# A change to a kernel

A Trainium2 kernel in raw Bass. Each change is traced through the code before it is run; then its result is given, and at the end why.

## The inputs

From the reference program:

~~~python
kernel_name = 'mk_xattn_ffn_d4_seqx_r8_519a21'
~~~

The reference program's inputs, by name, type and shape:

~~~text
x: float32 [32, 64, 128]
ctx_1024: float32 [32, 64, 128]
itok_SxS2_0_2016: int32 [64, 64]
L0_xattn_q_w: float32 [128, 128]
L0_xattn_q_b: float32 [128]
L0_xattn_k_w: float32 [128, 128]
L0_xattn_k_b: float32 [128]
L0_xattn_v_w: float32 [128, 128]
L0_xattn_v_b: float32 [128]
L0_xattn_o_w: float32 [128, 128]
L0_xattn_o_b: float32 [128]
L0_ffn_Wr: float32 [128, 8]
L0_ffn_W1: float32 [8, 128, 512]
L0_ffn_W2: float32 [8, 512, 128]
L1_xattn_w_q: float32 [128, 128]
L1_xattn_b_q: float32 [128]
L1_xattn_w_k: float32 [128, 128]
L1_xattn_b_k: float32 [128]
L1_xattn_w_v: float32 [128, 128]
L1_xattn_b_v: float32 [128]
L1_xattn_w_o: float32 [128, 128]
L1_xattn_b_o: float32 [128]
L1_ffn_ln_gamma: float32 [128]
L1_ffn_ln_beta: float32 [128]
L1_ffn_Wr: float32 [8, 128]
L1_ffn_W12: float32 [8, 1024, 128]
L1_ffn_W3: float32 [8, 128, 512]
L2_xattn_igate_w: float32 [8, 384]
L2_xattn_igate_b: float32 [8]
L2_xattn_fgate_w: float32 [8, 384]
L2_xattn_fgate_b: float32 [8]
L2_xattn_rpe: float32 [2017, 128]
L2_xattn_ln_w: float32 [128]
L2_xattn_ln_b: float32 [128]
L2_ffn_w_gate: float32 [128, 8]
L2_ffn_w1: float32 [8, 128, 256]
L2_ffn_w3: float32 [8, 128, 256]
L2_ffn_w2: float32 [8, 256, 128]
L3_xattn_Wq: float32 [128, 128]
L3_xattn_bq: float32 [128]
L3_xattn_Wk: float32 [128, 128]
L3_xattn_bk: float32 [128]
L3_xattn_Wv: float32 [128, 128]
L3_xattn_bv: float32 [128]
L3_xattn_Wo: float32 [128, 128]
L3_xattn_bo: float32 [128]
L3_ffn_router_w: float32 [16, 128]
L3_ffn_correction_bias: float32 [16]
L3_ffn_gate_w: float32 [16, 128, 32]
L3_ffn_up_w: float32 [16, 128, 32]
L3_ffn_down_w: float32 [16, 32, 128]
L3_ffn_shared_gate_w: float32 [256, 128]
L3_ffn_shared_up_w: float32 [256, 128]
L3_ffn_shared_down_w: float32 [128, 256]
~~~

## The kernel

This version passes the check below. Parts that the changes do not touch are left out, as marked.

~~~python
from contextlib import ExitStack, contextmanager
import numpy as np
import concourse.bass as bass
from concourse import mybir
F32 = mybir.dt.float32
BF16 = mybir.dt.bfloat16
ALU = mybir.AluOpType
ACT = mybir.ActivationFunctionType
AX = mybir.AxisListType
P = 128
D = 128
S = 64
NT = 16
H = 16
DH = D // H
# ... lines 16 to 21 stand in the diff
    parts = []
    def add(name, a):
        a = np.asarray(a, np.float32).reshape(P, -1)
        start = sum(x.shape[1] for x in parts)
        CONST_COLS[name] = (start, start + a.shape[1])
        parts.append(a)
    add("ident", np.eye(P))
    add("ones", np.ones((P, P)))
    add("tri", p[:, None] <= p[None, :])
    seq = p // S
    add("tri_seq", (p[:, None] <= p[None, :]) & (seq[:, None] == seq[None, :]))
    add("causal", np.where(np.arange(S)[None, :] <= (p % S)[:, None], 0.0, NEG))
    add("head_mask", ((p % S) // DH)[:, None] == np.arange(HG)[None, :])
    add("pair_mask", (p // S)[:, None] == np.arange(2)[None, :])
    half = DH // 2
    freqs = (1.0 / np.float32(10000.0) ** (np.arange(half, dtype=np.float32) / np.float32(half))).astype(np.float32)
    dim = (p % DH)
    ang = (np.arange(S, dtype=np.float32)[None, :] * freqs[dim % half][:, None]).astype(np.float32)
    cos, sin = np.cos(ang), np.sin(ang) * np.where(dim < half, -1.0, 1.0)[:, None]
    add("rope", np.stack([cos, cos, sin, sin, cos, cos, sin, sin], 1))
# ... lines 42 to 47 stand in the diff
    for q in range(4):
        for e in range(4):
            r[4 * q + e, q, 32 * e:32 * e + 32] = 1
    add("spread", r)
    return np.concatenate(parts, 1)
CONSTS = host_constants()
def alloc(nc, stack, sems=None):
    def sb(name, shape, dt=F32):
        return stack.enter_context(nc.sbuf_tensor(name, shape, dt))
    def ps(name, shape, dt=F32):
        return stack.enter_context(nc.psum_tensor(name, shape, dt))
    def sem(name):
        if sems is None:
            return stack.enter_context(nc.semaphore(name))
        sems.append(nc.alloc_semaphore(name))
        return sems[-1]
    return sb, ps, sem
@contextmanager
def stage(nc):
    sems = []
    with ExitStack() as stack:
        yield stack, sems
    nc.clear_and_free_semaphores(sems)
    nc.all_engine_barrier()
def pipeline(eng, body, first, last, peel=4):
    head = 6 if last > NT + 2 else peel
    tail = NT if (NT - head) % 2 == 0 else NT - 1
    for i in range(first, head):
        body(i, i % 2, i)
# ... lines 77 to 81 left out
def norm_stats(nc, stack, sems, tag, x):
    sb, ps, sem = alloc(nc, stack, sems)
    stats = sb(f"{tag}_stats", [P, NT, 6])
    mv = sb(f"{tag}_mv", [P, NT, 2])
    std = sb(f"{tag}_std", [P, NT])
    rstd = sb(f"{tag}_rstd", [P, NT])
    stats_ready, mv_ready = sem(f"{tag}_stats_ready"), sem(f"{tag}_mv_ready")
    std_ready, rstd_ready = sem(f"{tag}_std_ready"), sem(f"{tag}_rstd_ready")
    def on_vector(dve):
        for t in range(NT):
            nc.vector.bn_stats(stats[:, t, :], x[:, t, :]).then_inc(stats_ready, 1)
        for t in range(NT):
            dve.wait_ge(stats_ready, t + 1)
            nc.vector.bn_aggr(mv[:, t, :], stats[:, t, :]).then_inc(mv_ready, 1)
        dve.wait_ge(mv_ready, NT)
        nc.vector.tensor_scalar(std[:], mv[:, :, 1], 1e-5, None, ALU.add).then_inc(mv_ready, 1)
        dve.wait_ge(std_ready, 1)
        nc.vector.reciprocal(rstd[:], std[:]).then_inc(rstd_ready, 1)
# ... lines 100 to 104 left out
def attention(nc, tag, g, weights, cols, vcol, orow, rope):
    with stage(nc) as (stack, sems):
        sb, ps, sem = alloc(nc, stack, sems)
        x, ctxT, c, ident = g["x"], g["ctxT"], g["c"], g["c"]("ident")
        ones_row = c("ones")[0:1, :]
        wq, wqr, wk, wkr, wv, wo = weights
        mv, rstd, stats_on_vector, stats_on_scalar = norm_stats(nc, stack, sems, tag, x)
        scale = float(DH) ** -0.5
        xn = sb(f"{tag}_xn", [P, 2, D])
# ... lines 114 to 130 left out
        ps_t = ps(f"{tag}_ps_t", [P, G, 512])
# ... lines 132 to 134 left out
        ps_y = ps(f"{tag}_ps_y", [P, 512])
        V, XT, OT, O = ps_mix[:, 0:2 * D], ps_mix[:, 256:384], ps_mix[:, 384:512], ps_o[:, 0:288]
# ... lines 137 to 140 left out
        s = {n: sem(f"{tag}_{n}") for n in names}
        def live(edge, t):
            return edge is None or 0 <= t < NT
        with nc.Block() as block:
            @block.vector
            def _(dve):
                nc.vector.tensor_copy(vcols[:], vcol.broadcast_to([P, P])).then_inc(s["cleared"], 1)
# ... lines 148 to 212 left out
                    nc.vector.tensor_tensor(xt, ps_y[:, 0:D], xt, ALU.add).then_inc(s["x_ready"], 1)
# ... lines 214 to 301 left out
            def _(pe):
                pe.wait_ge(s["cleared"], 6)
# ... lines 304 to 306 left out
                def project(t, u, edge):
# ... lines 308 to 316 left out
                    for w, is_key in ((wq, False), (wqr, False), (wk, True), (wkr, True)):
                        if w is None:
                            continue
                        for k in range(G):
                            for b in range(2):
                                rhs = ctx2[:, u, b, 0] if is_key else xnT[:, u, S * b:S * b + S]
                                mm = nc.tensor.matmul(ps_qk[S * b:S * b + S, n, :], w[:, S * k:S * k + S], rhs,
                                                      start=True, stop=True)
                            n += 1
                    mm.then_inc(s["qk_ready"], 1)
# ... lines 327 to 337 left out
                def prob_transpose(t, u, edge):
                    for k in range(G):
# ... lines 340 to 342 left out
                        flat = pr[:, u, k].rearrange("p h k -> p (h k)")
                        for a in range(4):
                            mm = nc.tensor.transpose(ps_t[:, k, P * a:P * a + P], flat[:, P * a:P * a + P], ident)
                        mm.then_inc(s["pT_ready"], 1)
                def mix(i, u, edge):
                    if edge is None or i >= 1:
                        pe.wait_ge(s["mix_taken"], 4 * i)
                    mm = None
                    if live(edge, i - 2):
                        for b in range(2):
                            mm = nc.tensor.matmul(V[:, b * D:b * D + D], ctx2[:, u, b].rearrange("p a k -> p (a k)"),
                                                  wv, start=True, stop=True)
                    if live(edge, i):
                        pe.wait_ge(s["xn_ready"], i + 1)
                        mm = nc.tensor.transpose(XT, xn[:, u, :], ident)
                    if live(edge, i - 4):
                        pe.wait_ge(s["on_ready"], 2 * (i - 4) + 2)
                        mm = nc.tensor.transpose(OT, o[:, u, :], ident)
                    if mm is None:
                        pe.sem_inc(s["mix_ready"], 1)
                    else:
                        mm.then_inc(s["mix_ready"], 1)
                def weigh(t, u, edge):
# ... lines 366 to 368 left out
                    for a in range(H // 2):
                        mm = nc.tensor.matmul(O[:, 36 * a:36 * a + 36], prT[:, u, a, :],
                                              vb[:, u, a].rearrange("p b h d -> p (b h d)"), start=True, stop=True)
                    mm.then_inc(s["o_ready"], 1)
                def out_project(t, u, edge):
                    pe.wait_ge(s["mix_taken"], 4 * t + 20)
                    if edge is None or t >= 1:
                        pe.wait_ge(s["x_ready"], t)
                    else:
                        pe.wait_ge(s["ybias_ready"], 1)
                    nc.tensor.matmul(ps_y[:, 0:D], oT[:, u, :], wo, start=True, stop=True).then_inc(s["y_ready"], 1)
                def body(i, u, edge):
                    if live(edge, i - 1):
                        project(i - 1, 1 - u, edge)
                    if live(edge, i - 2):
                        scores(i - 2, u, edge, 0)
                    if live(edge, i - 3):
                        prob_transpose(i - 3, 1 - u, edge)
                    if live(edge, i - 2):
                        scores(i - 2, u, edge, 1)
                    mix(i, u, edge)
                    if live(edge, i - 3):
                        weigh(i - 3, 1 - u, edge)
                    if live(edge, i - 4):
                        out_project(i - 4, u, edge)
                pipeline(pe, body, 0, NT + 4)
class Steps:
    def __init__(self, eng, sem):
        self.eng, self.sem, self.n = eng, sem, 0
    def then(self, instruction):
# ... lines 399 to 404 stand in the diff
        x, c, ident = g["x"], g["c"], g["c"]("ident")
        E, E8 = n_route, NT * n_route
        again = kind == "capacity2"
        silu = kind != "capacity1"
        grouped = kind == "grouped"
        mv, rstd, stats_on_vector, stats_on_scalar = norm_stats(nc, stack, sems, tag, x)
        xn = sb(f"{tag}_xn", [P, NT, D])
        if again:
            mv2, rstd2, stats2_on_vector, stats2_on_scalar = norm_stats(nc, stack, sems, tag + "_again", xn)
        xT = sb(f"{tag}_xT", [P, NT * P])
        hT = sb(f"{tag}_hT", [P, 2, nf, 512])
        sg = sb(f"{tag}_sg", [P, 2, 512])
        lg = sb(f"{tag}_lg", [P, NT, E])
        gate = sb(f"{tag}_gate", [P, NT, E])
        W = [sb(f"{tag}_work{i}", [P, NT, E]) for i in range(6)]
        M = [sb(f"{tag}_max{i}", [P, NT]) for i in range(5)]
        grp = [sb(f"{tag}_grp{i}", [P, NT, 4]) for i in range(4)] if grouped else None
        gateT = spare[0:E, 0:NT * P] if grouped else None
        ps_g = ps(f"{tag}_ps_g", [P, 2, 512])
        ps_u = ps(f"{tag}_ps_u", [P, 2, 512])
        ps_y = ps(f"{tag}_ps_y", [P, 2, 512])
        ps_t = ps(f"{tag}_ps_t", [P, 512])
        ps_r = ps(f"{tag}_ps_r", [P, 512])
        names = ("xn_ready", "xT_ps_ready", "xT_ready", "logits_ready", "step", "exp_in", "exp_out", "sel_ready",
                 "ranks_ready", "gate_ready", "gateT_ps_ready", "gateT_ready", "dropped_ready",
                 "g_ready", "u_ready", "act_ready", "h_ready", "y_ready", "x_ready", "c_ready", "prod_ready")
        s = {n: sem(f"{tag}_{n}") for n in names}
        with nc.Block() as block:
            @block.vector
            def _(dve):
                step = Steps(dve, s["step"])
                stats_on_vector(dve)
                for t in range(NT):
                    nc.vector.tensor_scalar(xn[:, t, :], x[:, t, :], mv[:, t, 0:1], rstd[:, t:t + 1],
                                            ALU.subtract, ALU.mult).then_inc(s["xn_ready"], 1)
                if again:
                    dve.wait_ge(s["xn_ready"], NT)
                    stats2_on_vector(dve)
                    for t in range(NT):
                        nc.vector.tensor_scalar(xn[:, t, :], xn[:, t, :], mv2[:, t, 0:1], rstd2[:, t:t + 1],
                                                ALU.subtract, ALU.mult).then_inc(s["xn_ready"], 1)
                dve.wait_ge(s["logits_ready"], 1)
                logits = ps_r[:, 0:E8].rearrange("p (t e) -> p t e", e=E)
                full = [P, NT, E]
                def over(m, like=full):
                    return m.unsqueeze(2).broadcast_to(like)
                def tt(out, a, b, op):
                    step.then(nc.vector.tensor_tensor(out, a, b, op))
                def ts(out, a, s1, s2, op0, op1=ALU.bypass):
                    step.then(nc.vector.tensor_scalar(out, a, s1, s2, op0, op1))
                def red(out, a, op=ALU.max):
                    step.then(nc.vector.tensor_reduce(out, a, AX.X, op))
                def first_of_max(values, m, first, tmp, down, shape=full):
                    red(m, values)
                    tt(first, values, over(m, shape), ALU.is_equal)
                    tt(first, first, down, ALU.mult)
                    red(tmp, first)
                    tt(first, first, over(tmp, shape), ALU.is_equal)
                down = c(f"down{E}").unsqueeze(1).broadcast_to(full)
# ... lines 464 to 467 left out
                def ask_exp(n):
                    nc.vector.tensor_copy(W[5][:], W[4][:]).then_inc(s["exp_in"], 1)
                    dve.wait_ge(s["exp_out"], n)
                if kind in ("capacity1", "capacity2"):
# ... lines 472 to 485 left out
                    nc.vector.tensor_copy(W[1][:], W[0][:]).then_inc(s["sel_ready"], 1)
                    dve.wait_ge(s["ranks_ready"], 1)
# ... lines 488 to 686 left out
                    nc.tensor.matmul(ps_r[:, E8:2 * E8], c("tri"), sel, start=True, stop=True)
                    nc.tensor.matmul(ps_r[:, 2 * E8:3 * E8], c("ones"), sel, start=True, stop=True
                                     ).then_inc(s["ranks_ready"], 1)
# ... lines 690 to 723 left out
                def down(b, e):
                    n = b * n_exp + e
                    if silu:
                        pe.wait_ge(s["h_ready"], nf * (n + 1))
                    else:
                        pe.wait_ge(s["h_ready"], nf // 2 * (n + 1))
                        pe.wait_ge(s["act_ready"], nf // 2 * (n + 1))
                    if not (isinstance(n, int) and n < 2):
                        pe.wait_ge(s["x_ready"], 4 * (n - 1))
                    par = (b if n_exp == 1 else e) % 2
                    for k in range(4):
                        for f in range(nf):
                            mm = nc.tensor.matmul(ps_y[:, par, P * k:P * k + P], hT[:, par, f, P * k:P * k + P],
                                                  w_down(e, f), start=f == 0, stop=f == nf - 1)
                    mm.then_inc(s["y_ready"], 1)
# ... lines 739 to 747 left out
    def turn(b, first):
        for e in range(n_exp):
            ahead(b, e)
            if behind is not None and not (first and e == 0):
                behind(*((b, e - 1) if e else (b - 1, n_exp - 1)))
# ... lines 753 to 757 left out
def mlstm(nc, g, a, weights_free_arena, gate_w, gate_row, ln_w, ln_b):
    NH, C = 8, 16
    with stage(nc) as (stack, sems):
        sb, ps, sem = alloc(nc, stack, sems)
        x, ctxT, c, ident = g["x"], g["ctxT"], g["c"], g["c"]("ident")
        arena = weights_free_arena
        mv, rstd, stats_on_vector, stats_on_scalar = norm_stats(nc, stack, sems, "l2a", x)
# ... lines 765 to 769 left out
        xn = sb("l2a_xn", [P, 2, D])
        xT = sb("l2a_xT", [P, 2, P])
        hops = sb("l2a_hops", [P, 32], mybir.dt.int32)
        RING = 4
# ... lines 774 to 790 left out
        ps_g = ps("l2a_ps_g", [P, 512])
# ... lines 792 to 799 left out
        rows_in = [sem(f"l2a_rows_in{k}") for k in range(RING)]
        tile_in = [sem(f"l2a_tile_in{k}") for k in range(2)]
        scratch = nc.dram_tensor("max_scratch", (2, NT, NH, S), F32).ap()
        with nc.Block() as block:
            @block.sync
            def _(sp):
                sp.dma_start(hops[:], a["hops"]).then_inc(s["hops_ready"], 16)
                sp.wait_ge(s["maxT_ready"], 2)
                sp.dma_start(scratch.rearrange("b t h s -> (t h) b s"),
                             maxT[:].rearrange("p (b s) -> p b s", b=2)).then_inc(s["max_stored"], 16)
                sp.wait_ge(s["max_stored"], 16)
                def body(t, u, edge):
                    if edge is None or t >= 2:
                        sp.wait_ge(s["m1_ready"], t - 1)
                        sp.wait_ge(s["vb_ready"], t - 1)
                    for b in range(2):
                        src = scratch[b, bass.ds(t, 1)].rearrange("a h s -> a (h s)").broadcast_to([S, NH * S])
                        sp.dma_start(mb[S * b:S * b + S, u, :], src).then_inc(tile_in[u], 16)
                    sp.dma_start(ctx_t[:, u, :], a["ctx"][:, bass.ds(t, 1), :].rearrange("p a d -> p (a d)")
                                 ).then_inc(tile_in[u], 16)
                pipeline(sp, body, 0, NT)
# ... lines 821 to 867 left out
                    nc.gpsimd.tensor_tensor(xt, xt, y, ALU.add).then_inc(s["x_ready"], 1)
                def body(i, u, edge):
                    if edge is None or i < NT:
                        mask_max(i, u, edge)
                    if edge is None or 1 <= i < NT + 1:
                        weights(i - 1, 1 - u, edge)
                    if edge is None or 3 <= i:
                        finish(i - 3, 1 - u, edge)
                pipeline(pool, body, 0, NT + 3)
            @block.vector
            def _(dve):
                step = Steps(dve, s["step"])
# ... lines 880 to 912 left out
                    nc.vector.tensor_tensor_scan(maxT[:, S * b:S * b + S], c("ones")[:, 0:S],
                                                 ps_c[:, P + S * b:P + S * b + S], -3.0e38, ALU.mult, ALU.max
                                                 ).then_inc(s["maxT_ready"], 1)
# ... lines 916 to 935 left out
                def head_norm(t, u, edge):
                    n = [0]
                    def then(ins):
                        n[0] += 1
                        ins.then_inc(s["chain"], 1)
                        dve.wait_ge(s["chain"], 5 * t + n[0])
                    dve.wait_ge(s["o_ready"], t + 1)
                    dve.wait_ge(s["abs_ready"], t + 1)
                    O = ps_k[:, u, 0:NH * (C + 1)].rearrange("p (h c) -> p h c", h=NH)
# ... lines 945 to 963 left out
                def body(i, u, edge):
                    if edge is None or i < NT:
                        scores(i, u, edge)
                    if edge is None or 2 <= i < NT + 2:
                        head_norm(i - 2, u, edge)
                pipeline(dve, body, 0, NT + 2)
            @block.scalar
            def _(act):
# ... lines 972 to 983 left out
                nc.scalar.activation(floor_[:], floor_[:], ACT.Exp, scale=-1.0).then_inc(s["act_out"], 1)
                for j in range(16):
# ... lines 986 to 988 left out
                    nc.scalar.copy(pe_T[:, j % 2, :], ps_a[:, j % 2, 0:4 * S]).then_inc(s["peT_ready"], 1)
# ... lines 990 to 993 left out
                def body(i, u, edge):
                    if edge is None or i < NT:
                        act.wait_ge(s["m2_ready"], i + 1)
                        nc.scalar.activation(dt[:, u], dt[:, u], ACT.Exp, scale=-1.0).then_inc(s["exp_ready"], 1)
                    if edge is None or 2 <= i < NT + 2:
                        act.wait_ge(s["o_ready"], i - 1)
                        if edge is None or i >= 4:
                            act.wait_ge(s["x_head"], i - 3)
                        else:
                            act.wait_ge(s["gates_done"], 1)
                        O = ps_k[:, u, 0:NH * (C + 1)].rearrange("p (h c) -> p h c", h=NH)
                        nc.scalar.activation(absum[:, u, :], O[:, :, C], ACT.Abs).then_inc(s["abs_ready"], 1)
                pipeline(act, body, 0, NT + 2)
            @block.tensor
            def _(pe):
                pe.wait_ge(s["w_ready"], 1)
                def gate_mm(t):
                    pe.wait_ge(s["xT_ready"], t + 1)
                    dst = ps_g[:, 16 * t:16 * t + 16]
# ... lines 1013 to 1015 left out
                for t in range(NT):
                    pe.wait_ge(s["xn_ready"], t + 1)
                    if t >= 2:
                        pe.wait_ge(s["q_ready"], 2 * (t - 1))
                    nc.tensor.transpose(ps_x[:, t % 2, 0:P], xn[:, t % 2, :], ident).then_inc(s["xT_ps_ready"], 1)
# ... lines 1021 to 1030 left out
                nc.tensor.transpose(ps_c[:, 2 * P:3 * P], maxT[:], ident).then_inc(s["max_ps_ready"], 1)
                pe.wait_ge(s["q_ready"], 2 * NT)
                for j in range(17):
                    if j < 16:
                        if j >= 2:
                            pe.wait_ge(s["peT_ready"], j - 1)
                        for k in range(2):
                            r = 2 * j + k
                            pe.wait_ge(rows_in[r % RING], 16 * (r // RING + 1))
                            mm = nc.tensor.transpose(ps_a[:, j % 2, P * k:P * k + P], pe_rows[:, r % RING, :], ident)
                        mm.then_inc(s["peT_ps_ready"], 1)
                    if j >= 1:
# ... lines 1043 to 1046 left out
                        for v in range(4):
                            for b in range(2):
                                q = qz[:, b:2 * NT:2, :, 4 * i + v]
                                mm = nc.tensor.matmul(
                                    ps_k[S * b:S * b + S, i % 2, P * v:P * v + P].rearrange("p (t h) -> p t h", h=NH),
                                    pe_T[:, i % 2, S * v:S * v + S], q, start=True, stop=True)
                        mm.then_inc(s["khop_ps_ready"], 1)
                pe.wait_ge(s["ones"], 2)
                for t in range(NT + 1):
                    if t < NT:
# ... lines 1057 to 1060 left out
                        for b in range(2):
                            mm = nc.tensor.matmul(ps_a[S * b:S * b + S, t % 2, :].rearrange("p (h s) -> p h s", h=NH),
                                                  ctxT[:, P * t + S * b:P * t + S * b + S], qz[:, 2 * t + b],
                                                  start=True, stop=True)
                        mm.then_inc(s["s_ready"], 1)
                    if t >= 1:
# ... lines 1067 to 1073 left out
                        for b in range(2):
                            r = slice(S * b, S * b + S)
                            for h in range(NH):
                                mm = nc.tensor.matmul(ps_k[r, k % 2, (C + 1) * h:(C + 1) * (h + 1)],
                                                      cw[r, k % 2, S * h:S * h + S], vb[r, k % 2, h, :],
                                                      start=True, stop=True)
                        mm.then_inc(s["o_ready"], 1)
ATT = ["L0_q", "L0_q_turned", "L0_k", "L0_k_turned", "L0_v", "L0_o", "L1_q", "L1_k", "L1_v", "L1_o",
       "L3_q", "L3_k", "L3_v", "L3_o"]
ROWS = ["L0_o", "L1_o", "L3_o"]
STOP = 8
L0_W, L1_W, L2_W, L3_W = 8192, 12288, 6144, 2304
def build(nc, a, out):
    with ExitStack() as stack:
        sb, ps, sem = alloc(nc, stack)
        g = {}
        x = g["x"] = sb("x", [P, NT, D])
        ctxT = g["ctxT"] = sb("ctxT", [P, NT * P])
        consts = sb("consts", [P, CONSTS.shape[1]])
        att_w = sb("att_w", [P, len(ATT), D])
        att_col = sb("att_col", [P, 19])
        rows = sb("rows", [1, len(ROWS), D])
# ... lines 1096 to 1098 left out
        loaded = sem("loaded")
        casts = sem("casts")
        stored = sem("stored")
        def c(name):
            lo, hi = CONST_COLS[name]
            return consts[:, lo:hi]
        g["c"] = c
        arena = sb("arena", [P, L0_W + L1_W])
        late_w = sb("late_w", [P, L2_W + L3_W])
        routers = sb("routers", [P, 8 + 8 + 8 + 16])
        gate_w = sb("gate_w", [P, 3, 16])
# ... lines 1110 to 1116 stand in the diff
                                 (att_col, "att_col"), (rows, "rows")):
                    sp.dma_start(dst[:], a[src]).then_inc(loaded, 16)
                sp.dma_start(routers[:], a["routers"]).then_inc(loaded, 16)
                sp.dma_start(expert_col[:], a["expert_col"]).then_inc(loaded, 16)
                sp.dma_start(gate_w[:], a["gate_w"]).then_inc(loaded, 16)
                sp.dma_start(gate_row[:], a["gate_row"]).then_inc(loaded, 16)
                sp.wait_ge(loaded, 16 * 10)
                for n, dst in (("L0", arena[:, 0:L0_W]), ("L1", arena[:, L0_W:L0_W + L1_W]),
                               ("L2", late_w[:, 0:L2_W]), ("L3", late_w[:, L2_W:L2_W + L3_W])):
                    sp.dma_start(dst, a[f"{n}_experts"]).then_inc(ffn_loaded[n], 16)
            @block.vector
            def _(dve):
                dve.wait_ge(loaded, 16 * 10)
                nc.vector.tensor_scalar(gate_row[:, 1:9, :], gate_row[:, 1:9, :], 1.0, None, ALU.add
                                        ).then_inc(casts, 1)
                nc.vector.tensor_copy(ident_bf[:], c("ident")).then_inc(casts, 1)
                nc.vector.tensor_copy(causal_bf[:], c("causal")).then_inc(casts, 1)
                dve.wait_ge(casts, 3)
        w = {n: att_w[:, i, :] for i, n in enumerate(ATT)}
        r = {n: rows[:, i, :] for i, n in enumerate(ROWS)}
        attention(nc, "l0a", g, (w["L0_q"], w["L0_q_turned"], w["L0_k"], w["L0_k_turned"], w["L0_v"], w["L0_o"]),
                  att_col[:, 0:8], att_col[:, 16:17], r["L0_o"], rope=True)
# ... lines 1139 to 1158 stand in the diff
        if STOP >= 6:
            experts(nc, "l2f", g, "top2", 8, 2, 8, routers[:, 16:24],
                    lambda e, f: l2w[:, e * 256 + f * P:e * 256 + f * P + P],
                    lambda e, f: l2w[:, 2048 + e * 256 + f * P:2048 + e * 256 + f * P + P],
                    lambda e, f: l2w[:, 4096 + (e * 2 + f) * P:4096 + (e * 2 + f) * P + P],
                    ffn_loaded["L2"])
        if STOP >= 7:
            attention(nc, "l3a", g, (w["L3_q"], None, w["L3_k"], None, w["L3_v"], w["L3_o"]),
                      att_col[:, 12:16], att_col[:, 18:19], r["L3_o"], rope=False)
        if STOP >= 8:
            experts(nc, "l3f", g, "grouped", 1, 6, 16, routers[:, 24:40],
# ... lines 1170 to 1172 left out
                    ffn_loaded["L3"], cols={"bias": expert_col[:, 2:18]}, spare=arena)
        with nc.Block() as block:
            @block.sync
            def _(sp):
                sp.dma_start(out, x[:]).then_inc(stored, 16)
                sp.wait_ge(stored, 16)
def kernel(**inputs):
    import concourse.bacc as bacc
    from concourse.bass_utils import run_bass_kernel_spmd
    def two_halves(v):
        return np.concatenate([v.reshape(G, S).T] * 2, 0)
    v = {k: np.asarray(w) for k, w in inputs.items()}
    turn = (np.arange(D) // DH) * DH + (np.arange(D) + DH // 2) % DH
    att = {"L0_q": v["L0_xattn_q_w"].T, "L0_q_turned": v["L0_xattn_q_w"][turn].T,
# ... lines 1187 to 1235 left out
~~~

## The check

Each version is built for the chip and then run in the instruction-level simulator with its race detector on. The run must end, and the outputs must be finite and agree with the reference within bounds. A version can fail by a data race, a semaphore race, a deadlock, NaN or inf, wrong values, a read of memory that it has not written, or a refusal by the build. The simulator fills memory that was never written with NaN and refuses most reads of bytes that still belong to an earlier tile. The race detector takes semaphore waits and drains, with what follows from them, as order. Queue order serves between TensorE's matmuls and transposes, except in the row-tile case below; on another engine it does not order a compute instruction's write after an earlier compute instruction's read, whatever the distance. It also counts as data races, when nothing orders them, two engines on one PSUM bank and 32-partition quadrant, reads included; two matmuls from different row tiles of one tiling mode into one bank and quadrant; and two Pool instructions in which different Q7 cores both read or both write the same 16 partitions, the cores being counted from each operand's start partition. A wait on an engine's compute instruction covers its earlier compute instructions. Most reads of SBUF or PSUM bytes last written under another tensor's name are refused, padding included.

## Change 1, to the kernel above

~~~diff
--- before.py
+++ after.py
@@ -16,6 +16,8 @@
 G = 2
 HG = H // G
 NEG = -1.0e30
+L0_CAP = int(1.25 * NT * P / 8)
+L1_CAP = -(-int(np.ceil(NT * P * 2 * 1.25)) // 8)
 CONST_COLS = {}
 def host_constants():
     p = np.arange(P)
@@ -42,6 +44,8 @@
     add("down8", np.broadcast_to(8.0 - np.arange(8), (P, 8)))
     add("down16", np.broadcast_to(16.0 - np.arange(16), (P, 16)))
     add("down4", np.broadcast_to(4.0 - np.arange(4), (P, 4)))
+    for cap in (L0_CAP, L1_CAP):
+        add(f"first_slot{cap}", np.broadcast_to(np.arange(8.0) * cap - 1.0, (P, 8)))
     add("mask16", (p // 16)[:, None] == np.arange(8)[None, :])
     add("later", np.where((p % S)[:, None] <= np.arange(S)[None, :], 0.0, -NEG))
     r = np.zeros((P, 4, P))
@@ -399,6 +403,335 @@
         self.n += 1
         instruction.then_inc(self.sem, 1)
         self.eng.wait_ge(self.sem, self.n)
+def routed_experts(nc, tag, g, choices, cap, w_router, w_gate, w_up, w_down, weights_loaded, slots_in, slots_out,
+                   slots_cleared, norm_gain=None, norm_shift=None):
+    with stage(nc) as (stack, sems):
+        sb, ps, sem = alloc(nc, stack, sems)
+        x, c, ident = g["x"], g["c"], g["c"]("ident")
+        E, E8, NF, CH = 8, NT * 8, 4, 320
+        chunks = E * cap // CH
+        again = norm_gain is not None
+        swish = w_up is not None
+        bounds = E * cap - 1
+        mv, rstd, stats_on_vector, stats_on_scalar = norm_stats(nc, stack, sems, tag, x)
+        xn = sb(f"{tag}_xn", [P, NT, D])
+        if again:
+            mv2, rstd2, stats2_on_vector, stats2_on_scalar = norm_stats(nc, stack, sems, tag + "_again", xn)
+        xT = sb(f"{tag}_xT", [P, NT * P])
+        rows = sb(f"{tag}_rows", [P, 2, 3, D])
+        rT = sb(f"{tag}_rT", [P, 2, CH])
+        hT = sb(f"{tag}_hT", [P, 2, NF, CH])
+        sg = sb(f"{tag}_sg", [P, 2, CH])
+        y = sb(f"{tag}_y", [P, 2, 3, D])
+        lg = sb(f"{tag}_lg", [P, NT, E])
+        W = [sb(f"{tag}_work{i}", [P, NT, E]) for i in range(7)]
+        M = [sb(f"{tag}_max{i}", [P, NT]) for i in range(4)]
+        gates = [sb(f"{tag}_gate{k}", [P, NT]) for k in range(choices)]
+        slot = [sb(f"{tag}_slot{k}", [P, NT], mybir.dt.int32) for k in range(choices)]
+        back = [sb(f"{tag}_back{k}", [P, NT, D]) for k in range(choices)]
+        ps_g = ps(f"{tag}_ps_g", [P, 2, 512])
+        ps_u = ps(f"{tag}_ps_u", [P, 2, 512])
+        ps_y = ps(f"{tag}_ps_y", [P, 2, 512])
+        ps_t = ps(f"{tag}_ps_t", [P, 2, 512])
+        ps_r = ps_g[:, 0, :]
+        names = ("cleared", "xn_ready", "xT_ps_ready", "xT_ready", "logits_ready", "step", "exp_in", "exp_out",
+                 "sel_ready", "ranks_ready", "slots_ready", "sent", "rT_ps_ready", "rT_ready", "g_ready", "u_ready",
+                 "act_ready", "h_ready", "y_ps_ready", "y_ready", "x_ready")
+        s = {n: sem(f"{tag}_{n}") for n in names}
+        rows_in = [sem(f"{tag}_rows_in{u}") for u in range(2)]
+        y_out = [sem(f"{tag}_y_out{u}") for u in range(2)]
+        fetched = [sem(f"{tag}_fetched{t}") for t in range(4)]
+        def loop_chunks(eng, body, lag=0):
+            for ch in range(4):
+                body(ch, ch % 2, ch)
+            with eng.Fori(4, chunks - 1, 2) as ch:
+                for u in range(2):
+                    body(ch + u, u, None)
+            for ch in range(chunks, chunks + lag):
+                body(ch, ch % 2, ch)
+        def live(edge, ch):
+            return edge is None or 0 <= ch < chunks
+        with nc.Block() as block:
+            @block.sync
+            def _(sp):
+                sp.wait_ge(s["sent"], 16 * NT * choices)
+                def load(ch, u):
+                    part = slots_in[bass.ds(ch * CH, CH), :]
+                    sp.dma_start(rows[:, u, 0:2, :], part[0:256, :].rearrange("(a p) d -> p a d", p=P)
+                                 ).then_inc(rows_in[u], 16)
+                    sp.dma_start(rows[0:64, u, 2, :], part[256:CH, :]).then_inc(rows_in[u], 16)
+                def body(ch, u, edge):
+                    if live(edge, ch):
+                        if edge is None or ch >= 2:
+                            sp.wait_ge(s["rT_ps_ready"], ch - 1)
+                        load(ch, u)
+                loop_chunks(sp, body)
+            @block.gpsimd
+            def _(pool):
+                for k in range(choices):
+                    nc.gpsimd.memset(back[k][:], 0.0).then_inc(s["cleared"], 1)
+                pool.wait_ge(slots_cleared, 16)
+                pool.wait_ge(s["xn_ready"], NT * (1 + again))
+                pool.wait_ge(s["slots_ready"], choices)
+                for t in range(NT):
+                    for k in range(choices):
+                        nc.gpsimd.indirect_dma_start(
+                            out=slots_in, out_offset=bass.IndirectOffsetOnAxis(ap=slot[k][:, t:t + 1], axis=0),
+                            in_=xn[:, t, :], in_offset=None, bounds_check=bounds, oob_is_err=False
+                            ).then_inc(s["sent"], 16)
+                pool.wait_ge(s["cleared"], choices)
+                def store(ch, u, edge):
+                    pool.wait_ge(s["y_ready"], ch + 1)
+                    part = slots_out[bass.ds(ch * CH, CH), :]
+                    nc.gpsimd.dma_start(part[0:256, :].rearrange("(a p) d -> p a d", p=P), y[:, u, 0:2, :]
+                                        ).then_inc(y_out[u], 16)
+                    nc.gpsimd.dma_start(part[256:CH, :], y[0:64, u, 2, :]).then_inc(y_out[u], 16)
+                loop_chunks(pool, store)
+                for u in range(2):
+                    pool.wait_ge(y_out[u], 32 * (chunks // 2))
+                for t in range(NT):
+                    for k in range(choices):
+                        nc.gpsimd.indirect_dma_start(
+                            out=back[k][:, t, :], out_offset=None, in_=slots_out,
+                            in_offset=bass.IndirectOffsetOnAxis(ap=slot[k][:, t:t + 1], axis=0),
+                            bounds_check=bounds, oob_is_err=False).then_inc(fetched[t // 4], 16)
+            @block.vector
+            def _(dve):
+                step = Steps(dve, s["step"])
+                stats_on_vector(dve)
+                for t in range(NT):
+                    nc.vector.tensor_scalar(xn[:, t, :], x[:, t, :], mv[:, t, 0:1], rstd[:, t:t + 1],
+                                            ALU.subtract, ALU.mult).then_inc(s["xn_ready"], 1)
+                if again:
+                    dve.wait_ge(s["xn_ready"], NT)
+                    stats2_on_vector(dve)
+                    for t in range(NT):
+                        nc.vector.tensor_scalar(xn[:, t, :], xn[:, t, :], mv2[:, t, 0:1], rstd2[:, t:t + 1],
+                                                ALU.subtract, ALU.mult).then_inc(s["xn_ready"], 1)
+                dve.wait_ge(s["logits_ready"], 1)
+                logits = ps_r[:, 0:E8].rearrange("p (t e) -> p t e", e=E)
+                full = [P, NT, E]
+                def over(m):
+                    return m.unsqueeze(2).broadcast_to(full)
+                def per_expert(name):
+                    return c(name).unsqueeze(1).broadcast_to(full)
+                def tt(out, a, b, op):
+                    step.then(nc.vector.tensor_tensor(out, a, b, op))
+                def ts(out, a, s1, s2, op0, op1=ALU.bypass):
+                    step.then(nc.vector.tensor_scalar(out, a, s1, s2, op0, op1))
+                def red(out, a, op=ALU.max):
+                    step.then(nc.vector.tensor_reduce(out, a, AX.X, op))
+                def first_of_max(values, m, first, tmp):
+                    red(m, values)
+                    tt(first, values, over(m), ALU.is_equal)
+                    tt(first, first, per_expert("down8"), ALU.mult)
+                    red(tmp, first)
+                    tt(first, first, over(tmp), ALU.is_equal)
+                lo, ex, chosen, ranks = lg[:], W[5][:], W[2][:], W[4][:]
+                first = [W[0][:], W[1][:]]
+                if again:
+                    ts(lo, logits, 10000.0, -10000.0, ALU.min, ALU.max)
+                else:
+                    step.then(nc.vector.tensor_copy(lo, logits))
+                red(M[0][:], lo)
+                nc.vector.tensor_tensor(ex, lo, over(M[0][:]), ALU.subtract).then_inc(s["exp_in"], 1)
+                dve.wait_ge(s["exp_out"], 1)
+                if choices == 1:
+                    first_of_max(lo, M[2][:], first[0], M[3][:])
+                    sel = first[0]
+                else:
+                    first_of_max(ex, M[2][:], first[0], M[3][:])
+                    ts(first[1], first[0], -2.0, None, ALU.mult)
+                    tt(W[3][:], first[1], ex, ALU.add)
+                    first_of_max(W[3][:], M[2][:], first[1], M[3][:])
+                    sel = chosen
+                    tt(chosen, first[0], first[1], ALU.add)
+                nc.vector.tensor_copy(W[6][:], sel).then_inc(s["sel_ready"], 1)
+                red(M[1][:], ex, ALU.add)
+                if choices == 2:
+                    ts(M[1][:], M[1][:], 1e-12, None, ALU.add)
+                step.then(nc.vector.reciprocal(M[1][:], M[1][:]))
+                dve.wait_ge(s["ranks_ready"], 1)
+                by_expert = lambda a: a.rearrange("p t e -> p (t e)").rearrange("p (e t) -> p e t", t=NT)
+                flat = lambda a: a.rearrange("p t e -> p (t e)")
+                tot, run, keep = W[2][:], W[3][:], W[6][:]
+                step.then(nc.vector.tensor_copy(by_expert(tot), ps_r[:, 2 * E8:3 * E8].rearrange("p (t e) -> p e t", e=E)))
+                step.then(nc.vector.memset(keep, 1.0))
+                step.then(nc.vector.memset(by_expert(keep)[:, :, 0:1], 0.0))
+                step.then(nc.vector.tensor_tensor_scan(flat(run), flat(keep), flat(tot), 0.0, ALU.mult, ALU.add))
+                tt(run, run, tot, ALU.subtract)
+                tt(ranks, ps_r[:, E8:2 * E8].rearrange("p (t e) -> p t e", e=E),
+                   flat(run).rearrange("p (e t) -> p t e", t=NT), ALU.add)
+                ts(W[2][:], ranks, float(cap), None, ALU.is_le)
+                tt(ranks, ranks, per_expert(f"first_slot{cap}"), ALU.add)
+                tt(W[3][:], ex, over(M[1][:]), ALU.mult)
+                for k in range(choices):
+                    tt(W[6][:], first[k], W[2][:], ALU.mult)
+                    red(M[2][:], W[6][:], ALU.add)
+                    tt(W[6][:], W[6][:], W[3][:], ALU.mult)
+                    red(gates[k][:], W[6][:], ALU.add)
+                    tt(W[6][:], first[k], ranks, ALU.mult)
+                    red(M[0][:], W[6][:], ALU.add)
+                    ts(M[3][:], M[2][:], -1.0e6, 1.0e6, ALU.mult, ALU.add)
+                    tt(M[0][:], M[0][:], M[3][:], ALU.add)
+                    nc.vector.tensor_copy(slot[k][:], M[0][:]).then_inc(s["slots_ready"], 1)
+                    dve.wait_ge(s["slots_ready"], k + 1)
+                if choices == 1:
+                    ts(M[2][:], M[2][:], -1.0, 1.0, ALU.mult, ALU.add)
+                    for t in range(NT):
+                        nc.vector.scalar_tensor_tensor(out=x[:, t, :], in0=xn[:, t, :], scalar=M[2][:, t:t + 1],
+                                                       in1=x[:, t, :], op0=ALU.mult, op1=ALU.add
+                                                       ).then_inc(s["x_ready"], 1)
+                    dve.wait_ge(s["x_ready"], NT)
+                def body(ch, u, edge):
+                    if live(edge, ch):
+                        for f in range(NF):
+                            if swish:
+                                dve.wait_ge(s["act_ready"], NF * ch + f + 1)
+                                dve.wait_ge(s["u_ready"], NF * ch + f + 1)
+                            elif f % 2:
+                                dve.wait_ge(s["g_ready"], NF * ch + f + 1)
+                            else:
+                                continue
+                            if f < 2 and (edge is None or ch >= 2):
+                                dve.wait_ge(s["y_ps_ready"], ch - 1)
+                            if swish:
+                                ins = nc.vector.tensor_tensor(hT[:, u, f, :], sg[:, f % 2, :], ps_u[:, f % 2, 0:CH],
+                                                              ALU.mult)
+                            else:
+                                ins = nc.vector.tensor_scalar(hT[:, u, f, :], ps_g[:, f % 2, 0:CH], 0.0, None, ALU.max)
+                            ins.then_inc(s["h_ready"], 1)
+                    if live(edge, ch - 1):
+                        v = 1 - u
+                        dve.wait_ge(s["y_ps_ready"], ch)
+                        if edge is None or ch >= 3:
+                            dve.wait_ge(y_out[v], 16 * (ch - 1 - v))
+                        nc.vector.tensor_copy(y[:, v, 0:2, :], ps_y[:, v, 0:256].rearrange("p (a d) -> p a d", a=2))
+                        nc.vector.tensor_copy(y[0:64, v, 2, :], ps_y[0:64, v, 256:384]).then_inc(s["y_ready"], 1)
+                loop_chunks(dve, body, 1)
+                base = NT if choices == 1 else 0
+                for t in range(NT):
+                    dve.wait_ge(fetched[t // 4], 16 * choices * 4)
+                    for k in range(choices):
+                        if k:
+                            dve.wait_ge(s["x_ready"], base + choices * t + k)
+                        nc.vector.scalar_tensor_tensor(out=x[:, t, :], in0=back[k][:, t, :], scalar=gates[k][:, t:t + 1],
+                                                       in1=x[:, t, :], op0=ALU.mult, op1=ALU.add
+                                                       ).then_inc(s["x_ready"], 1)
+            @block.scalar
+            def _(act):
+                stats_on_scalar(act)
+                if again:
+                    stats2_on_scalar(act)
+                for q in range(4):
+                    act.wait_ge(s["xT_ps_ready"], q + 1)
+                    if again:
+                        nc.scalar.activation(xT[:, 512 * q:512 * q + 512], ps_t[:, q % 2, :], ACT.Identity,
+                                             bias=norm_shift, scale=norm_gain).then_inc(s["xT_ready"], 1)
+                    else:
+                        nc.scalar.copy(xT[:, 512 * q:512 * q + 512], ps_t[:, q % 2, :]).then_inc(s["xT_ready"], 1)
+                act.wait_ge(s["exp_in"], 1)
+                nc.scalar.activation(W[5][:], W[5][:], ACT.Exp).then_inc(s["exp_out"], 1)
+                def body(ch, u, edge):
+                    if live(edge, ch):
+                        act.wait_ge(s["rT_ps_ready"], ch + 1)
+                        if edge is None or ch >= 2:
+                            act.wait_ge(s["g_ready"], NF * (ch - 1))
+                            if swish:
+                                act.wait_ge(s["u_ready"], NF * (ch - 1))
+                        if again:
+                            nc.scalar.activation(rT[:, u, :], ps_t[:, u, 0:CH], ACT.Identity, bias=norm_shift,
+                                                 scale=norm_gain).then_inc(s["rT_ready"], 1)
+                        else:
+                            nc.scalar.copy(rT[:, u, :], ps_t[:, u, 0:CH]).then_inc(s["rT_ready"], 1)
+                    if live(edge, ch - 1):
+                        t, v = ch - 1, 1 - u
+                        for f in range(0, NF, 1 if swish else 2):
+                            m = NF * t + f
+                            act.wait_ge(s["g_ready"], m + 1)
+                            if swish:
+                                if edge is None or m >= 2:
+                                    act.wait_ge(s["h_ready"], m - 1)
+                                nc.scalar.activation(sg[:, f % 2, :], ps_g[:, f % 2, 0:CH], ACT.Silu
+                                                     ).then_inc(s["act_ready"], 1)
+                            else:
+                                if f == 0 and (edge is None or t >= 2):
+                                    act.wait_ge(s["y_ps_ready"], t - 1)
+                                nc.scalar.activation(hT[:, v, f, :], ps_g[:, f % 2, 0:CH], ACT.Relu
+                                                     ).then_inc(s["act_ready"], 1)
+                loop_chunks(act, body, 1)
+            @block.tensor
+            def _(pe):
+                pe.wait_ge(weights_loaded, 16)
+                for q in range(4):
+                    if q >= 2:
+                        pe.wait_ge(s["xT_ready"], q - 1)
+                    for k in range(4):
+                        t = 4 * q + k
+                        pe.wait_ge(s["xn_ready"], t + 1 + (NT if again else 0))
+                        mm = nc.tensor.transpose(ps_t[:, q % 2, P * k:P * k + P], xn[:, t, :], ident)
+                    mm.then_inc(s["xT_ps_ready"], 1)
+                for t in range(NT):
+                    pe.wait_ge(s["xT_ready"], t // 4 + 1)
+                    mm = nc.tensor.matmul(ps_r[:, E * t:E * t + E], xT[:, P * t:P * t + P], w_router,
+                                          start=True, stop=True)
+                mm.then_inc(s["logits_ready"], 1)
+                pe.wait_ge(s["sel_ready"], 1)
+                sel = W[6][:].rearrange("p t e -> p (t e)")
+                nc.tensor.matmul(ps_r[:, E8:2 * E8], c("tri"), sel, start=True, stop=True)
+                nc.tensor.matmul(ps_r[:, 2 * E8:3 * E8], c("ones"), sel, start=True, stop=True
+                                 ).then_inc(s["ranks_ready"], 1)
+                pe.wait_ge(s["slots_ready"], choices)
+                def turn(ch):
+                    pe.wait_ge(rows_in[ch % 2], 32 * (ch // 2 + 1))
+                    if ch >= 2:
+                        pe.wait_ge(s["rT_ready"], ch - 1)
+                    for a in range(3):
+                        n = P if a < 2 else 64
+                        mm = nc.tensor.transpose(ps_t[:, ch % 2, P * a:P * a + n], rows[0:n, ch % 2, a, :],
+                                                 ident[0:n, 0:n])
+                    mm.then_inc(s["rT_ps_ready"], 1)
+                def up(ch):
+                    e = ch * CH // cap
+                    pe.wait_ge(s["rT_ready"], ch + 1)
+                    for f in range(NF):
+                        m = NF * ch + f
+                        if m >= 2:
+                            if swish:
+                                pe.wait_ge(s["act_ready"], m - 1)
+                            elif f % 2:
+                                pe.wait_ge(s["h_ready"], 2 * ch + (f - 1) // 2)
+                            else:
+                                pe.wait_ge(s["act_ready"], 2 * ch + f // 2)
+                        nc.tensor.matmul(ps_g[:, f % 2, 0:CH], w_gate(e, f), rT[:, ch % 2, :], start=True, stop=True
+                                         ).then_inc(s["g_ready"], 1)
+                        if swish:
+                            if m >= 2:
+                                pe.wait_ge(s["h_ready"], m - 1)
+                            nc.tensor.matmul(ps_u[:, f % 2, 0:CH], w_up(e, f), rT[:, ch % 2, :], start=True, stop=True
+                                             ).then_inc(s["u_ready"], 1)
+                def down(ch):
+                    e = ch * CH // cap
+                    pe.wait_ge(s["h_ready"], (NF if swish else NF // 2) * (ch + 1))
+                    if not swish:
+                        pe.wait_ge(s["act_ready"], NF // 2 * (ch + 1))
+                    if ch >= 2:
+                        pe.wait_ge(s["y_ready"], ch - 1)
+                    for a in range(3):
+                        n = P if a < 2 else 64
+                        for f in range(NF):
+                            mm = nc.tensor.matmul(ps_y[0:n, ch % 2, P * a:P * a + P],
+                                                  hT[:, ch % 2, f, P * a:P * a + n], w_down(e, f),
+                                                  start=f == 0, stop=f == NF - 1)
+                    mm.then_inc(s["y_ps_ready"], 1)
+                turn(0)
+                for ch in range(chunks):
+                    if ch + 1 < chunks:
+                        turn(ch + 1)
+                    up(ch)
+                    if ch:
+                        down(ch - 1)
+                down(chunks - 1)
 def experts(nc, tag, g, kind, n_exp, nf, n_route, w_router, w_gate, w_up, w_down, weights_loaded, cols=None, capacity=None, spare=None):
     with stage(nc) as (stack, sems):
         sb, ps, sem = alloc(nc, stack, sems)
@@ -1110,7 +1443,22 @@
         gate_row = sb("gate_row", [P, 17, 16])
         expert_col = sb("expert_col", [P, 2 + 16])
         ffn_loaded = {n: sem(f"ffn_loaded_{n}") for n in ("L0", "L1", "L2", "L3")}
+        slots_cleared = {n: sem(f"slots_cleared_{n}") for n in ("L0", "L1")}
+        zeros_ready = sem("zeros_ready")
+        l0_in, l0_out = (nc.dram_tensor(f"l0_slots_{n}", (8 * L0_CAP, D), F32).ap() for n in ("in", "out"))
+        l1_in, l1_out = (nc.dram_tensor(f"l1_slots_{n}", (8 * L1_CAP, D), F32).ap() for n in ("in", "out"))
+        zeros = sb("zeros", [P, 512])
         with nc.Block() as block:
+            @block.gpsimd
+            def _(pool):
+                nc.gpsimd.memset(zeros[:], 0.0).then_inc(zeros_ready, 1)
+            @block.scalar
+            def _(act):
+                act.wait_ge(zeros_ready, 1)
+                for n, dst, cap in (("L0", l0_in, L0_CAP), ("L1", l1_in, L1_CAP)):
+                    blocks = 8 * cap * D // (P * 512)
+                    act.dma_start(dst.rearrange("(p a r) d -> p a (r d)", p=P, a=blocks),
+                                  zeros[:].unsqueeze(1).broadcast_to([P, blocks, 512])).then_inc(slots_cleared[n], 16)
             @block.sync
             def _(sp):
                 for dst, src in ((consts, "consts"), (x, "x"), (ctxT, "ctxT"), (att_w, "att_w"),
@@ -1139,20 +1487,20 @@
         l0w, l1w = arena[:, 0:L0_W], arena[:, L0_W:L0_W + L1_W]
         l2w, l3w = late_w[:, 0:L2_W], late_w[:, L2_W:L2_W + L3_W]
         if STOP >= 2:
-            experts(nc, "l0f", g, "capacity1", 8, 4, 8, routers[:, 0:8],
-                    lambda e, f: l0w[:, e * 512 + f * P:e * 512 + f * P + P], None,
-                    lambda e, f: l0w[:, 4096 + (e * 4 + f) * P:4096 + (e * 4 + f) * P + P],
-                    ffn_loaded["L0"], capacity=int(1.25 * NT * P / 8))
+            routed_experts(nc, "l0f", g, 1, L0_CAP, routers[:, 0:8],
+                           lambda e, f: l0w[:, e * 512 + f * P:e * 512 + f * P + P], None,
+                           lambda e, f: l0w[:, 4096 + (e * 4 + f) * P:4096 + (e * 4 + f) * P + P],
+                           ffn_loaded["L0"], l0_in, l0_out, slots_cleared["L0"])
         if STOP >= 3:
             attention(nc, "l1a", g, (w["L1_q"], None, w["L1_k"], None, w["L1_v"], w["L1_o"]),
                       att_col[:, 8:12], att_col[:, 17:18], r["L1_o"], rope=False)
         if STOP >= 4:
-            experts(nc, "l1f", g, "capacity2", 8, 4, 8, routers[:, 8:16],
-                    lambda e, f: l1w[:, e * 1024 + f * P:e * 1024 + f * P + P],
-                    lambda e, f: l1w[:, e * 1024 + 512 + f * P:e * 1024 + 512 + f * P + P],
-                    lambda e, f: l1w[:, 8192 + (e * 4 + f) * P:8192 + (e * 4 + f) * P + P],
-                    ffn_loaded["L1"], cols={"gamma": expert_col[:, 0:1], "beta": expert_col[:, 1:2]},
-                    capacity=-(-int(np.ceil(NT * P * 2 * 1.25)) // 8))
+            routed_experts(nc, "l1f", g, 2, L1_CAP, routers[:, 8:16],
+                           lambda e, f: l1w[:, e * 1024 + f * P:e * 1024 + f * P + P],
+                           lambda e, f: l1w[:, e * 1024 + 512 + f * P:e * 1024 + 512 + f * P + P],
+                           lambda e, f: l1w[:, 8192 + (e * 4 + f) * P:8192 + (e * 4 + f) * P + P],
+                           ffn_loaded["L1"], l1_in, l1_out, slots_cleared["L1"],
+                           norm_gain=expert_col[:, 0:1], norm_shift=expert_col[:, 1:2])
         if STOP >= 5:
             mlstm(nc, g, a, arena, gate_w, gate_row[:, 0, :], gate_row[:, 1:9, :].rearrange("p a b -> p (a b)"),
                   gate_row[:, 9:17, :].rearrange("p a b -> p (a b)"))
~~~

### Trace

1. Hunks in order.
 - `L0_CAP`, `L1_CAP`: int(1.25·2048/8)=320 and 5120/8=640.
 - Constants `first_slot320`, `first_slot640`, 8 columns each.
 - New `routed_experts`: SBUF `xn`, `xT`, `rows`, `rT`, `hT`, `sg`, `y`, `lg`, `W`, `M`, `gates`, `slot`, `back`; PSUM `ps_g`, `ps_u`, `ps_y`, `ps_t` (2 banks each, 8 in all) with `ps_r` on bank 0 of `ps_g`; 21 named semaphores plus `rows_in`, `y_out`, `fetched`.
 - `build`: four DRAM slot tensors, `zeros`, a Pool memset and two ACT DMAs.
 - Layers 0 and 1 call `routed_experts`.

2. Clearing. For L0, `blocks`=2560·128/65536=5, so r=2560/(128·5)=4 and r·d=512, matching `zeros`. For L1, blocks=10 and r=4. ACT waits `zeros_ready` 1. Pool waits `slots_cleared` 16 before any scatter. The semaphores come from the outer stack, so no stage clears them. Every row of `slots_in` is therefore written before it is read.

3. Space, since it looks tight. Persistent bytes per partition: x 8192, ctxT 8192, consts 1726 columns = 6904, att_w 7168, att_col 76, rows 1536, the two bf16 tiles about 384, arena 81920, late_w 33792, routers 160, gate_w 192, gate_row 1088, expert_col 72, zeros 2048. The sum is 151724. The L1 stage adds: two norm sets 1280, xn 8192, xT 8192, rows 3072, rT 2560, hT 10240, sg 2560, y 3072, lg 512, W 3584, M 256, gates 128, slot 128, back 16384, in all 60160. The total is 211884 against 212992 (208 KiB, the Trainium skill's approximate usable size). It fits by about 1.1 KB, with alignment padding costing some tens of bytes. Lines 1096 to 1098 are left out, so this is close but shows no overflow. The attention totals cannot be formed.

4. Ranks and slots. PE writes logits to ps_g bank 0 columns 0:128; DVE reads them into `lo`. PE waits `sel_ready` before writing columns 128:384, and DVE waits `ranks_ready`. The first-matmul flag clears bits, not data, and the logits are already copied. In the scan, `keep` is 0 at t=0 of each expert, so `run` is an inclusive sum per expert; subtracting `tot` makes it exclusive. `tri` gives an inclusive in-tile rank, so the slot is rank + e·cap − 1. The first token of expert 1 in L0 gets 1+319=320, which is right. A dropped token gets +1e6 and lies above `bounds`=2559 or 5119, so it is skipped. Fp32 is exact here.

5. Reuse of `W` and `M` on DVE. `W[6]` is copied from `sel`, read by PE, then overwritten by `memset(keep, 1.0)` after `ranks_ready`, which follows PE's read and, through `sel_ready`, the copy. `W[2]` (`chosen`) is overwritten by `tot` after the same wait. `M[0]`, read by the subtract into `ex`, is settled by `exp_out`. The `slot` copy reads `M[0]`, and `dve.wait_ge(s["slots_ready"], k + 1)` closes it before the next k. Everything else goes through `step`.

6. Scatter. Pool waits `xn_ready` 16 (or 32 with `again`) and `slots_ready`. Kept slots are distinct within and across choices, so no row is written twice. SP waits `sent` 16·16·choices = 256 or 512, the full count, so the data has landed; the Trainium skill requires just that. Do the indirect writes race with one another if taken as whole-tensor ranges? The true addresses are disjoint; how the detector bounds them is not visible in the code, so no failure is established.

7. Row loads. `chunks` is 8 or 16; the loop does 0..3, then pairs from 4 to the end (4,6 or 4..14). `rows_in[u]` gets 32 per chunk. PE waits 32·(ch//2+1): chunk 0 32, chunk 4 96. SP's load of chunk 2 waits `rT_ps_ready` 1, i.e. turn(0) finished, so its wait had passed and no later increment can fill an earlier count. Rows 64:128 of block 2 are never read (`n`=64 there). Transposes fill columns 0:320 of `ps_t`.

8. `ps_t` and `rT`. turn(2) waits `rT_ready` 1, the copy of chunk 0. turn(0) and turn(1) follow router matmuls that waited `xT_ready` 4. ACT overwrites rT[0] for chunk 2 after `g_ready` 4, plus `u_ready` 4 when swish. The K=64 transpose at row 0 is a single row tile of its mode, so there is no pair of row tiles in one bank.

9. Up, without swish. ACT serves even f on bank 0 and DVE odd f on bank 1. At ch=1: f=0 waits act 2 (chunk 0 f=2 read), f=1 waits h 2, f=2 waits act 3, f=3 waits h 3. Each covers the previous reader. up(0) writes bank 0 only after `slots_ready`, behind DVE's last rank read. No bank is shared by two engines at once.

10. Up, with swish. ps_g at m waits act m−1, ps_u waits h m−1, `sg` waits h m−1, and DVE waits act m+1 and u m+1. For m=2 these are 1, 1, 1 and 3. The first three meet exactly the use two steps back.

11. `hT`, down and `y`. DVE and ACT refill hT for chunk 2 after `y_ps_ready` 1. down(2) waits `y_ready` 1. DVE's copy of chunk t waits `y_out[v]` 16·(t−v): t=2 gives 32, t=3 gives 32, t=4 gives 64, t=7 gives 96, each the full count for t−2. The first of the two copies has no increment, but the second's covers it. `ps_y[64:128, , 256:384]` is neither written nor read.

12. Deadlock. PE order is turn(ch+1), up(ch), down(ch−1). ACT in body ch+1 copies rT(ch+1), then handles chunk ch. turn(ch+1) comes before up(ch), so ACT reaches the activations up(ch) needs. The rT(ch+1) copy waits g_ready 4·ch, i.e. up(ch−1), already served in body ch. DVE body ch makes h(ch), then waits `y_ps_ready` ch, from down(ch−1), which PE issues after up(ch). Tail: body(chunks) handles the last chunk on ACT and DVE, and PE's down(chunks−1) is fed. No cycle.

13. Return. Pool waits both `y_out` for 32·chunks/2 (128 or 256), so `slots_out` is wholly written. `back` is memset and waited through `cleared`, so skipped rows stay 0 with gate 0. DVE waits fetched 64 or 128, the full four-tile count. For choices=2, k=1 waits x_ready 2t+1. For choices=1, the pass-through adds xn times the dropped flag and waits `x_ready` 16 before the combine.

14. Values in L1. The scattered rows are normalised without gain; `rT` applies gain and shift, just as `xT` does. Empty slots become the shift vector, but no token fetches them. e = ch·320//640 gives two chunks per expert. The old gate lines are left out, so the normalisation cannot be compared.

15. Legality. No DVE instruction has two PSUM inputs; Pool touches only SBUF and DMA; 320 fp32 columns fit a bank; DVE's SBUF pairs start at partition 0.

16. Weighing. No order or count fails. The riskiest access is the scatter into `slots_in` followed by SP's chunk reads, closed by `sp.wait_ge(s["sent"], 16 * NT * choices)`. What remains is the thin SBUF margin and how indirect writes are bounded. The forecast is a pass.

Verdict before the run: it passes the check (chance of passing: 77 in 100).

### Result

The version passed the check.

## Why change 1 passed

A near version failed with a semaphore race:

~~~text
SemaphoreRace: The program ends on core 0 but no engine of the core is ordered after these semaphore increments. Wait for each on core 0 before the program ends (a plain Pool drain also waits for Pool's own DMAs):
  semaphore $108 slots_cleared_L1: Activation (I-57) (incremented it to 16)
~~~

From that version to this one:

~~~diff
--- before.py
+++ after.py
@@ -466,11 +466,5 @@
                             sp.wait_ge(s["rT_ps_ready"], ch - 1)
                         load(ch, u)
-                    if live(edge, ch - 2):
-                        sp.wait_ge(s["y_ready"], ch - 1)
-                        part = slots_out[bass.ds((ch - 2) * CH, CH), :]
-                        sp.dma_start(part[0:256, :].rearrange("(a p) d -> p a d", p=P), y[:, u, 0:2, :]
-                                     ).then_inc(y_out[u], 16)
-                        sp.dma_start(part[256:CH, :], y[0:64, u, 2, :]).then_inc(y_out[u], 16)
-                loop_chunks(sp, body, 2)
+                loop_chunks(sp, body)
             @block.gpsimd
             def _(pool):
@@ -487,4 +481,11 @@
                             ).then_inc(s["sent"], 16)
                 pool.wait_ge(s["cleared"], choices)
+                def store(ch, u, edge):
+                    pool.wait_ge(s["y_ready"], ch + 1)
+                    part = slots_out[bass.ds(ch * CH, CH), :]
+                    nc.gpsimd.dma_start(part[0:256, :].rearrange("(a p) d -> p a d", p=P), y[:, u, 0:2, :]
+                                        ).then_inc(y_out[u], 16)
+                    nc.gpsimd.dma_start(part[256:CH, :], y[0:64, u, 2, :]).then_inc(y_out[u], 16)
+                loop_chunks(pool, store)
                 for u in range(2):
                     pool.wait_ge(y_out[u], 32 * (chunks // 2))
@@ -1414,5 +1415,5 @@
        "L3_q", "L3_k", "L3_v", "L3_o"]
 ROWS = ["L0_o", "L1_o", "L3_o"]
-STOP = 2
+STOP = 8
 L0_W, L1_W, L2_W, L3_W = 8192, 12288, 6144, 2304
 def build(nc, a, out):
~~~

The new ACT DMAs raise an outer-stack semaphore for each layer: `.then_inc(slots_cleared[n], 16)` over `("L0", ...)` and `("L1", ...)`. The simulator's message gives the deciding rule: a DMA's increment must have some engine of the core ordered after it before the program ends. The only wait on these semaphores is Pool's `pool.wait_ge(slots_cleared, 16)` inside `routed_experts`, so each one's wait exists only if its layer is built. Here `STOP = 8` makes both `if STOP >= 2:` and `if STOP >= 4:` true, and each semaphore gets its wait at 16. The same wait puts the zero fill of the slots before the scatter.

The near version has `STOP = 2`. It still issues both clearing DMAs, but the L1 call is never built. The message names exactly that increment: `slots_cleared_L1`, incremented to 16 by Activation. L0, whose wait was built, is not reported.

The near diff also moves the stores of `y` from SP to Pool. The message names nothing there, and that move without the `STOP` change was not run.

On a chip. No chip run of this version is shown, and a pass in the simulator leaves that open.

The trace in hindsight. The forecast was right. Step 2 holds the protecting line, "Pool waits `slots_cleared` 16 before any scatter", but uses it only for the bytes. No step asks whether both increments are waited for before the program ends, or ties that to `STOP`.

Recounting gives the same 1726 constant columns, 60160 and 211884 bytes, and the same `y_out` waits of 32, 64 and 96.

The result settles the doubt of step 3, where lines were left out and about 1.1 KB was spare: the build fits. It settles that of step 6 too: the detector accepted the indirect writes. Step 14 could not compare the normalisation with left-out lines; the values now agree.

To carry over. When a change adds semaphores raised by DMAs in set-up and waited on only inside optional layers, check for each one that the build switch really emits its wait, since this checker refuses a DMA's increment that no engine is ordered after at the program's end.
